# Plan scheduling: unfinished side work carried from one pair's attention block into the next, with a new spacing for the position jobs

A Trainium2 kernel in raw Bass, reviewed for correctness before it was run.

## The reference

~~~python
import numpy as np
import jax
import jax.numpy as jnp
def _softmax(x, axis=-1):
    return jax.nn.softmax(x, axis=axis)
def _gelu(x):
    return jax.nn.gelu(x, approximate=True)
def _silu(x):
    return jax.nn.silu(x)
def _sigmoid(x):
    return jax.nn.sigmoid(x)
def _layernorm(x, axis=-1, eps=1e-05):
    m = jnp.mean(x, axis=axis, keepdims=True)
    v = jnp.var(x, axis=axis, keepdims=True)
    return (x - m) / jnp.sqrt(v + eps)
def _scatter_add(tgt, idx, src, axis=0):
    return tgt.at[idx].add(src)
def _segment_sum(src, seg, n):
    return jax.ops.segment_sum(src, seg, n)
kernel_name = 'mk_hybrid_d1_jaxref_r8_3297d6'
def setup_inputs(seed: int=0):
    np.random.seed(seed)
    _w = jnp.asarray
    def _L0_attn_a_setup():
        import jax, jax.numpy as jnp
        import numpy as np
        D_MODEL = 128
        N_HEADS = 16
        D_HEAD = D_MODEL // N_HEADS
        BATCH = 2
        SEQ = 256
        key = jax.random.key(seed)
        ks = jax.random.split(key, 5)
        s = 1.0 / np.sqrt(D_MODEL)
        return {'x': jax.random.normal(ks[0], (BATCH, SEQ, D_MODEL), dtype=jnp.float32), 'W_qkv': jax.random.normal(ks[1], (3 * D_MODEL, D_MODEL), dtype=jnp.float32) * s, 'b_qkv': jax.random.normal(ks[2], (3 * D_MODEL,), dtype=jnp.float32) * 0.01, 'W_out': jax.random.normal(ks[3], (D_MODEL, D_MODEL), dtype=jnp.float32) * s, 'b_out': jax.random.normal(ks[4], (D_MODEL,), dtype=jnp.float32) * 0.01}
    _L0_attn_a_in = _L0_attn_a_setup()
    def _L0_attn_b_setup():
        import jax, jax.numpy as jnp
        import numpy as np
        N_HEADS = 16
        BUCKETS = 32
        MAX_REL = 64
        ATT_SPAN = BUCKETS
        LN_EPS = 1e-07
        def make_log_bucket_position(relative_pos, bucket_size, max_position):
            sign = jnp.sign(relative_pos)
            mid = bucket_size // 2
            abs_pos = jnp.where((relative_pos < mid) & (relative_pos > -mid), mid - 1, jnp.abs(relative_pos))
            log_pos = jnp.ceil(jnp.log(abs_pos / mid) / jnp.log((max_position - 1) / mid) * (mid - 1)) + mid
            bucket_pos = jnp.where(abs_pos <= mid, abs_pos, log_pos * sign)
            return bucket_pos.astype(jnp.int32)
        def build_relative_position(q_size, k_size, bucket_size, max_position):
            rel = jnp.arange(q_size)[:, None] - jnp.arange(k_size)[None, :]
            rel = make_log_bucket_position(rel, bucket_size, max_position)
            return rel.astype(jnp.int32)
        key = jax.random.key(seed)
        ks = jax.random.split(key, 16)
        B, S, H = (4, 128, 128)
        std = 0.02
        inp = {'hidden_states': jax.random.normal(ks[0], (B, S, H), jnp.float32), 'attention_mask': jnp.ones((B, S), jnp.float32), 'rel_embeddings': jax.random.normal(ks[1], (2 * ATT_SPAN, H), jnp.float32) * std, 'Wq': jax.random.normal(ks[2], (H, H), jnp.float32) * std, 'bq': jnp.zeros((H,), jnp.float32), 'Wk': jax.random.normal(ks[3], (H, H), jnp.float32) * std, 'bk': jnp.zeros((H,), jnp.float32), 'Wv': jax.random.normal(ks[4], (H, H), jnp.float32) * std, 'bv': jnp.zeros((H,), jnp.float32), 'Wo': jax.random.normal(ks[5], (H, H), jnp.float32) * std, 'bo': jnp.zeros((H,), jnp.float32), 'ln_scale': jnp.ones((H,), jnp.float32), 'ln_bias': jnp.zeros((H,), jnp.float32)}
        return inp
    _L0_attn_b_in = _L0_attn_b_setup()
    def _L0_ffn_setup():
        import jax, jax.numpy as jnp
        import numpy as np
        E = 8
        D = 128
        DO = 128
        R = 64
        H = 32
        B, T = (8, 256)
        key = jax.random.key(seed)
        ks = jax.random.split(key, 12)
        s = lambda k, shape, fan: jax.random.normal(k, shape, jnp.float32) / np.sqrt(fan)
        return {'x': jax.random.normal(ks[0], (B, T, D), jnp.float32), 'W_base': s(ks[1], (D, DO), D), 'b_base': jnp.zeros((DO,), jnp.float32), 'Wd1': s(ks[2], (E, D, H), D), 'bd1': jnp.zeros((E, H), jnp.float32), 'Wd2': s(ks[3], (E, H, D), H), 'bd2': jnp.zeros((E, D), jnp.float32), 'Wa_down': s(ks[4], (E, D, R), D), 'ba_down': jnp.zeros((E, R), jnp.float32), 'Wa_up': s(ks[5], (E, R, DO), R), 'ba_up': jnp.zeros((E, DO), jnp.float32)}
    _L0_ffn_in = _L0_ffn_setup()
    _d = {'L0_attn_a_x': _L0_attn_a_in['x'], 'L0_attn_a_W_qkv': _L0_attn_a_in['W_qkv'], 'L0_attn_a_b_qkv': _L0_attn_a_in['b_qkv'], 'L0_attn_a_W_out': _L0_attn_a_in['W_out'], 'L0_attn_a_b_out': _L0_attn_a_in['b_out'], 'L0_attn_b_attention_mask': _L0_attn_b_in['attention_mask'], 'L0_attn_b_rel_embeddings': _L0_attn_b_in['rel_embeddings'], 'L0_attn_b_Wq': _L0_attn_b_in['Wq'], 'L0_attn_b_bq': _L0_attn_b_in['bq'], 'L0_attn_b_Wk': _L0_attn_b_in['Wk'], 'L0_attn_b_bk': _L0_attn_b_in['bk'], 'L0_attn_b_Wv': _L0_attn_b_in['Wv'], 'L0_attn_b_bv': _L0_attn_b_in['bv'], 'L0_attn_b_Wo': _L0_attn_b_in['Wo'], 'L0_attn_b_bo': _L0_attn_b_in['bo'], 'L0_attn_b_ln_scale': _L0_attn_b_in['ln_scale'], 'L0_attn_b_ln_bias': _L0_attn_b_in['ln_bias'], 'L0_ffn_W_base': _L0_ffn_in['W_base'], 'L0_ffn_b_base': _L0_ffn_in['b_base'], 'L0_ffn_Wd1': _L0_ffn_in['Wd1'], 'L0_ffn_bd1': _L0_ffn_in['bd1'], 'L0_ffn_Wd2': _L0_ffn_in['Wd2'], 'L0_ffn_bd2': _L0_ffn_in['bd2'], 'L0_ffn_Wa_down': _L0_ffn_in['Wa_down'], 'L0_ffn_ba_down': _L0_ffn_in['ba_down'], 'L0_ffn_Wa_up': _L0_ffn_in['Wa_up'], 'L0_ffn_ba_up': _L0_ffn_in['ba_up']}
    _x0 = _d['L0_attn_a_x']
    _d['L0_attn_a_x'] = jax.random.normal(jax.random.fold_in(jax.random.key(seed), 1), (8, 256, 128), dtype=_x0.dtype)
    del _x0
    return _d
def reference(L0_attn_a_x, L0_attn_a_W_qkv, L0_attn_a_b_qkv, L0_attn_a_W_out, L0_attn_a_b_out, L0_attn_b_attention_mask, L0_attn_b_rel_embeddings, L0_attn_b_Wq, L0_attn_b_bq, L0_attn_b_Wk, L0_attn_b_bk, L0_attn_b_Wv, L0_attn_b_bv, L0_attn_b_Wo, L0_attn_b_bo, L0_attn_b_ln_scale, L0_attn_b_ln_bias, L0_ffn_W_base, L0_ffn_b_base, L0_ffn_Wd1, L0_ffn_bd1, L0_ffn_Wd2, L0_ffn_bd2, L0_ffn_Wa_down, L0_ffn_ba_down, L0_ffn_Wa_up, L0_ffn_ba_up):
    def _L0_attn_a_ref(x, W_qkv, b_qkv, W_out, b_out):
        import jax, jax.numpy as jnp
        import numpy as np
        D_MODEL = 128
        N_HEADS = 16
        D_HEAD = D_MODEL // N_HEADS
        BATCH = 2
        SEQ = 256
        b, s, d = x.shape
        qkv = x @ W_qkv.T + b_qkv
        qkv = qkv.reshape(b, s, N_HEADS, 3 * D_HEAD)
        q = qkv[..., :D_HEAD]
        k = qkv[..., D_HEAD:2 * D_HEAD]
        v = qkv[..., 2 * D_HEAD:]
        scale = np.sqrt(D_HEAD).astype(np.float32)
        scores = jnp.einsum('bqhd,bkhd->bhqk', q, k) / scale
        attn = jax.nn.softmax(scores, axis=-1)
        out = jnp.einsum('bhqk,bkhd->bqhd', attn, v)
        out = out.reshape(b, s, d)
        return out @ W_out.T + b_out
    def _L0_attn_b_ref(hidden_states, attention_mask, rel_embeddings, Wq, bq, Wk, bk, Wv, bv, Wo, bo, ln_scale, ln_bias):
        import jax, jax.numpy as jnp
        import numpy as np
        N_HEADS = 16
        BUCKETS = 32
        MAX_REL = 64
        ATT_SPAN = BUCKETS
        LN_EPS = 1e-07
        def make_log_bucket_position(relative_pos, bucket_size, max_position):
            sign = jnp.sign(relative_pos)
            mid = bucket_size // 2
            abs_pos = jnp.where((relative_pos < mid) & (relative_pos > -mid), mid - 1, jnp.abs(relative_pos))
            log_pos = jnp.ceil(jnp.log(abs_pos / mid) / jnp.log((max_position - 1) / mid) * (mid - 1)) + mid
            bucket_pos = jnp.where(abs_pos <= mid, abs_pos, log_pos * sign)
            return bucket_pos.astype(jnp.int32)
        def build_relative_position(q_size, k_size, bucket_size, max_position):
            rel = jnp.arange(q_size)[:, None] - jnp.arange(k_size)[None, :]
            rel = make_log_bucket_position(rel, bucket_size, max_position)
            return rel.astype(jnp.int32)
        B, S, H = hidden_states.shape
        nH = N_HEADS
        d = H // nH
        def split_heads(x):
            return jnp.transpose(x.reshape(B, S, nH, d), (0, 2, 1, 3))
        q = split_heads(hidden_states @ Wq + bq)
        k = split_heads(hidden_states @ Wk + bk)
        v = split_heads(hidden_states @ Wv + bv)
        scale_factor = 3
        scale = jnp.sqrt(jnp.asarray(d * scale_factor, hidden_states.dtype))
        scores = jnp.einsum('bhqd,bhkd->bhqk', q, k) / scale
        rel = build_relative_position(S, S, BUCKETS, MAX_REL)
        pos_k = (rel_embeddings @ Wk + bk).reshape(2 * ATT_SPAN, nH, d)
        pos_k = jnp.transpose(pos_k, (1, 0, 2))
        c2p_att = jnp.einsum('bhqd,hpd->bhqp', q, pos_k)
        c2p_pos = jnp.clip(rel + ATT_SPAN, 0, 2 * ATT_SPAN - 1)
        c2p = jnp.take_along_axis(c2p_att, jnp.broadcast_to(c2p_pos[None, None], (B, nH, S, S)), axis=-1)
        p2c_pos = jnp.clip(-rel + ATT_SPAN, 0, 2 * ATT_SPAN - 1)
        p2c_att = jnp.einsum('bhkd,hpd->bhkp', k, pos_k)
        p2c = jnp.take_along_axis(p2c_att, jnp.broadcast_to(p2c_pos[None, None], (B, nH, S, S)), axis=-1)
        p2c = jnp.swapaxes(p2c, -1, -2)
        scores = scores + (c2p + p2c) / scale
        probs = jax.nn.softmax(scores, axis=-1)
        ctx = jnp.einsum('bhqk,bhkd->bhqd', probs, v)
        ctx = jnp.transpose(ctx, (0, 2, 1, 3)).reshape(B, S, H)
        out = ctx @ Wo + bo + hidden_states
        mu = jnp.mean(out, axis=-1, keepdims=True)
        var = jnp.mean(jnp.square(out - mu), axis=-1, keepdims=True)
        out = (out - mu) * jax.lax.rsqrt(var + LN_EPS) * ln_scale + ln_bias
        return out
    def _L0_ffn_ref(x, W_base, b_base, Wd1, bd1, Wd2, bd2, Wa_down, ba_down, Wa_up, ba_up):
        import jax, jax.numpy as jnp
        import numpy as np
        E = 8
        D = 128
        DO = 128
        R = 64
        H = 32
        B, T = (8, 256)
        base = jnp.einsum('btd,do->bto', x, W_base) + b_base
        h = jax.nn.relu(jnp.einsum('btd,edh->ebth', x, Wd1) + bd1[:, None, None, :])
        recon = jnp.einsum('ebth,ehd->ebtd', h, Wd2) + bd2[:, None, None, :]
        losses = jnp.mean((recon - x[None]) ** 2, axis=(2, 3))
        idx = jnp.argmin(losses, axis=0)
        a = jax.nn.relu(jnp.einsum('btd,bdr->btr', x, Wa_down[idx]) + ba_down[idx][:, None, :])
        adapter_out = jnp.einsum('btr,bro->bto', a, Wa_up[idx]) + ba_up[idx][:, None, :]
        return base + adapter_out
    x = L0_attn_a_x
    x = x + _L0_attn_a_ref(_layernorm(x, axis=-1), L0_attn_a_W_qkv, L0_attn_a_b_qkv, L0_attn_a_W_out, L0_attn_a_b_out)
    x = x + _L0_ffn_ref(_layernorm(x, axis=-1), L0_ffn_W_base, L0_ffn_b_base, L0_ffn_Wd1, L0_ffn_bd1, L0_ffn_Wd2, L0_ffn_bd2, L0_ffn_Wa_down, L0_ffn_ba_down, L0_ffn_Wa_up, L0_ffn_ba_up)
    x = x + _L0_attn_b_ref(_layernorm(x, axis=-1), L0_attn_b_attention_mask, L0_attn_b_rel_embeddings, L0_attn_b_Wq, L0_attn_b_bq, L0_attn_b_Wk, L0_attn_b_bk, L0_attn_b_Wv, L0_attn_b_bv, L0_attn_b_Wo, L0_attn_b_bo, L0_attn_b_ln_scale, L0_attn_b_ln_bias)
    x = x + _L0_ffn_ref(_layernorm(x, axis=-1), L0_ffn_W_base, L0_ffn_b_base, L0_ffn_Wd1, L0_ffn_bd1, L0_ffn_Wd2, L0_ffn_bd2, L0_ffn_Wa_down, L0_ffn_ba_down, L0_ffn_Wa_up, L0_ffn_ba_up)
    return x
_drawn_inputs = setup_inputs
def setup_inputs(seed=0):
    import zlib
    import numpy as np
    out = dict(_drawn_inputs(seed))
    spreads = {'L0_attn_b_bq': (0.0, 0.8),
     'L0_attn_b_bk': (0.0, 0.8),
     'L0_attn_b_bv': (0.0, 0.8),
     'L0_attn_b_bo': (0.0, 0.1),
     'L0_attn_b_ln_scale': (1.0, 0.2),
     'L0_attn_b_ln_bias': (0.0, 0.1),
     'L0_ffn_b_base': (0.0, 0.1),
     'L0_ffn_bd1': (0.0, 0.1),
     'L0_ffn_bd2': (0.0, 0.1),
     'L0_ffn_ba_down': (0.0, 0.1),
     'L0_ffn_ba_up': (0.0, 0.1)}
    factors = {'L0_attn_b_rel_embeddings': 8.0,
     'L0_attn_b_Wq': 64.0,
     'L0_attn_b_Wk': 64.0,
     'L0_attn_a_b_qkv': 6.675,
     'L0_attn_a_b_out': 5.696,
     'L0_attn_b_Wv': 7.159,
     'L0_attn_b_Wo': 4.778}
    for name, (base, spread) in spreads.items():
        noise = np.random.default_rng([zlib.crc32(name.encode()), seed]).standard_normal(out[name].shape)
        drawn = base * np.exp(spread * noise) if base else spread * noise
        out[name] = jnp.asarray(drawn.astype(out[name].dtype))
    for name, factor in factors.items():
        out[name] = (out[name] * factor).astype(out[name].dtype)
    return out
~~~

## The kernel before

This version passed the check below.

Parts that the change does not touch are left out, as marked.

~~~python
from contextlib import ExitStack
import numpy as np
import concourse.bass as bass
from concourse import mybir
from concourse.alu_op_type import AluOpType as ALU
F32 = mybir.dt.float32
BF16 = mybir.dt.bfloat16
ACT = mybir.ActivationFunctionType
AX = mybir.AxisListType
P = 128
D = 128
NH = 16
DH = D // NH
SEQ = 256
NB = 2
NT = NB * SEQ // P
TOK = NB * SEQ
HC = 4
NG = NB * 2
NCH = NG * NH // HC
BH = NB * NH
VC = 32
PARTS = 3
KS = PARTS * PARTS * DH
NE, HE, R = 8, 32, 64
SELW = R + D + 1
SPAN, MAX_REL = 32, 64
NIDX = 32
CEN_C, CEN_P = SPAN + SPAN // 2 - 1, SPAN - SPAN // 2 + 1
EPS_LN, EPS_B = 1e-5, 1e-7
SCALE_A = 1.0 / float(np.sqrt(np.float32(DH)))
SCALE_B = 1.0 / float(np.sqrt(np.float32(3 * DH)))
RELW = 2 * SEQ
def relative_buckets():
    rel = np.arange(-(SEQ - 1), SEQ)
    mid = SPAN // 2
    a = np.where((rel < mid) & (rel > -mid), mid - 1, np.abs(rel)).astype(np.float32)
    steps = np.log(a / np.float32(mid)) / np.log(np.float32((MAX_REL - 1) / mid)) * np.float32(mid - 1)
    log_pos = np.ceil(steps.astype(np.float32)) + mid
    return np.where(a <= mid, a, log_pos * np.sign(rel)).astype(np.int32)
def constant_table():
    bucket = dict(zip(range(-(SEQ - 1), SEQ), relative_buckets()))
    order_c = list(range(0, 16)) + list(range(48, 64))
    order_p = list(range(0, 17)) + list(range(49, 64))
    ohc = np.zeros((P, RELW), np.float32)
    ohp = np.zeros((P, RELW), np.float32)
    for r, _ in bucket.items():
        c = int(np.clip(bucket[r] + SPAN, 0, 2 * SPAN - 1))
        p = int(np.clip(-bucket[-r] + SPAN, 0, 2 * SPAN - 1))
        for part in range(PARTS):
            if c != CEN_C:
                ohc[part * NIDX + order_c.index(c), SEQ - 1 - r] = 1.0
            if p != CEN_P:
                ohp[part * NIDX + order_p.index(p), SEQ - 1 + r] = 1.0
    mask = np.zeros((P, NH), np.float32)
    for p in range(P):
        h = p % NH
        mask[p, (h % 4) * 4 + h // 4] = 1.0
    iota = np.broadcast_to(np.arange(NE, dtype=np.float32), (P, NE))
    return np.ascontiguousarray(np.concatenate([np.eye(P, dtype=np.float32), mask, iota, ohc, ohp], axis=1))
C_ID, C_MASK = 0, P
C_IOTA = C_MASK + NH
CW = C_IOTA + NE
class Signal:
    def __init__(self, sem, keys, step=1):
        self.sem, self.step = sem, step
        self.place = {k: n + 1 for n, k in enumerate(keys)}
        assert len(self.place) == len(keys)
    def at(self, key):
        return self.place[key] * self.step
PAIRS = 8 // NB
CHUNKS = [(L, p, i) for L in "ab" for p in range(PAIRS) for i in range(NCH)]
NUMBER = {c: g for g, c in enumerate(CHUNKS)}
POS = 8
DJ = 8
def group(n):
    L, p, i = CHUNKS[HC * n]
    m = i // HC
    return (L, p, m // 2, m % 2) if L == "a" else (L, p, m % 2, m // 2)
def front_steps(L, p):
    slots = [[("norm1", L, p)], [], [("norm2", L, p)], [("xt", L, p)], [],
             [("q", L, p)], [("k", L, p)]]
    if L == "b":
        for n in range(POS + 1):
            slots.append(([("att", p, n)] if n < POS else []) + ([("att_late", p, n - 1)] if n else []))
    return slots + [[("split1", L, p)], [("v", L, p)], [("split2", L, p), ("load_qk", L, p)]]
def ffn_steps(s, p):
    slots = [[("norm1", s, p)], [], [("norm2", s, p)], [("xt", s, p)], [], [("h", s, p, 0)], [("h", s, p, 1)], []]
    slots += [[("rec", s, p, e)] + ([("square", s, p, e - 1)] if e else []) for e in range(NE)]
    slots += [[("square", s, p, NE - 1)], [("loss", s, p)]] + [[("pick", s, p, n)] for n in range(4)]
    slots += [[("act", s, p)], [], [("ffo", s, p)]]
    if s == "g":
        slots.append([("store", p)])
    return slots
def inner_steps(p):
    return [[("norm1", "n", p)], [], [("norm2", "n", p), ("inner", p)], []]
BANK_JOBS = ("xt", "q", "k", "att", "v", "h", "rec", "loss", "act", "ffo", "OB", "OT", "OP")
JOB_GAP, ATT_GAP, CARRY = 2, 3, 0
def make_plan():
    last = PAIRS - 1
    assert PAIRS == 4
    sides = {
        ("a", 0): [(0, front_steps("a", 1))],
        ("a", 1): [(0, front_steps("a", 2)), (20, ffn_steps("f", 0))],
        ("a", 2): [(0, front_steps("a", 3)), (20, ffn_steps("f", 1))],
        ("a", 3): [(0, front_steps("b", 0))],
        ("b", 0): [(6, front_steps("b", 1)), (0, ffn_steps("f", 2))],
        ("b", 1): [(22, inner_steps(0)), (0, front_steps("b", 2)), (0, ffn_steps("f", 3))],
        ("b", 2): [(22, inner_steps(1)), (0, front_steps("b", 3)), (0, ffn_steps("g", 0))],
        ("b", 3): [(22, inner_steps(2)), (0, ffn_steps("g", 1)), (0, ffn_steps("g", 2))],
    }
    plan = [s for slot in front_steps("a", 0) for s in slot] + [("v_copy", "a", 0)]
    due = []
    done = set()
    count = start = last_job = 0
    side = []
    def emit(steps, side):
        nonlocal count, due, last_job
        plan.extend(steps)
        count += 1
        steps_due = [s for when, s in sorted(d for d in due if d[0] <= count)]
        plan.extend(steps_due)
        due = [d for d in due if d[0] > count]
        for s in steps:
            if s[0] == "PV" and s[3] % HC == HC - 1:
                n = NUMBER[s[1:]] // HC
                plan.append(("OM", n))
                due += [(count + 3, ("OB", n)), (count + 6, ("OT", n)), (count + 9, ("OP", n))]
        for step in steps_due:
            if step[0] in BANK_JOBS:
                last_job = count
        if side:
            jobs = [s[0] for s in side[0][1] if s[0] in BANK_JOBS]
            gap = ATT_GAP if jobs == ["att"] else JOB_GAP
            if count - start >= side[0][0] and (not jobs or count - last_job >= gap):
                plan.extend(side.pop(0)[1])
                if jobs:
                    last_job = count
    def weigh(g):
        if g < 0 or g in done:
            return []
        done.add(g)
        nxt = [("v_copy",) + CHUNKS[g + 1][:2]] if g % NCH == NCH - 1 and g + 1 < len(CHUNKS) else []
        return [("PV",) + CHUNKS[g]] + nxt
    turned = set()
    def turn(g):
        if g < 0 or g in turned:
            return []
        turned.add(g)
        return [("T",) + CHUNKS[g]]
    for L in "ab":
        for p in range(PAIRS):
            start = count
            side += [(first, slot) for first, slots in sides[L, p] for slot in slots]
            for i in range(NCH):
                g = NUMBER[L, p, i]
                if L == "b" and i % (NCH // 2) == 0:
                    jobs = [(p, i * 2 // NCH, c, j) for c in "cp" for j in range(DJ)]
                    for m, key in enumerate(jobs):
                        emit([("D",) + key], side)
                        if m == 1:
                            emit(turn(g - 1), side)
                        if m == 3:
                            emit(weigh(g - 2), side)
                        if m == 6:
                            emit(weigh(g - 1), side)
                emit([("S", L, p, i)], side)
                for steps in (turn(g - 1), weigh(g - 2)):
                    if steps:
                        emit(steps, side)
            if L == "a" or p == last or CARRY == 0:
                while side:
                    plan.extend(side.pop(0)[1])
    emit(turn(len(CHUNKS) - 1), [])
    emit(weigh(len(CHUNKS) - 2), [])
    emit(weigh(len(CHUNKS) - 1), [])
    while due:
        emit([], [])
    for slot in inner_steps(last) + ffn_steps("g", last):
        plan.extend(slot)
    return plan
def build(nc, t):
    with ExitStack() as ctx:
        def sb(name, shape, dt=F32):
            return ctx.enter_context(nc.sbuf_tensor(name, shape, dt))
        def sem(name):
            return ctx.enter_context(nc.semaphore(name))
        cst = sb("cst", [P, CW])
        ident = cst[:, C_ID:C_ID + P]
        iota = cst[:, C_IOTA:C_IOTA + NE]
        oh_c = sb("oh_c", [P, RELW], BF16)
        oh_p = sb("oh_p", [P, RELW], BF16)
        ones = sb("ones", [P, P])
        neg_half = sb("neg_half", [P, NT])
        wq, wk, wv, wo = ({L: sb(f"{n}_{L}", [P, D]) for L in "ab"} for n in ("wq", "wk", "wv", "wo"))
        bq, bk = ({L: sb(f"{n}_{L}", [P, 1]) for L in "ab"} for n in ("bq", "bk"))
        bv, bo = ({L: sb(f"{n}_{L}", [P, D]) for L in "ab"} for n in ("bv", "bo"))
        centre = sb("centre", [P, 2])
        ln_s, ln_b = sb("ln_s", [P, D]), sb("ln_b", [P, D])
        pos_w = {y: sb(f"pos_w_{y}", [P, 4, NIDX, 4]) for y in "cp"}
        w_base = sb("w_base", [P, D])
        wd1 = sb("wd1", [P, NE, HE])
        bd1 = sb("bd1", [P, 2])
        wd2 = sb("wd2", [P, NE, D])
        bd2 = sb("bd2", [P, NE])
        w_all = sb("w_all", [P, NE, SELW])
        x = sb("x", [P, PAIRS, NT, D])
        xn = sb("xn", [P, 2, NT, D])
        xnT = sb("xnT", [P, TOK])
        stats = sb("stats", [P, NT, 6])
        mv = sb("mv", [P, NT, 2])
        ve = sb("ve", [P, NT])
        rstd = sb("rstd", [P, NT])
        parts = sb("parts", [P, PARTS * 2 * TOK], BF16)
        qk_parts = parts[:].rearrange("p (s n t) -> p s n t", s=PARTS, n=2)
        att_parts = parts[:].rearrange("p (n s g t) -> p n s g t", n=2, s=PARTS, g=2)
        v = sb("v", [P, NT, NH, VC])
        stack_0 = sb("stack_0", [KS, 2, NB, NH, SEQ], BF16)
        prob = sb("prob", [P, 2, HC, SEQ])
        probT = sb("probT", [P, 2, HC, 2, P])
        qk = sb("qk", [P, 2, TOK])
        rest = sb("rest", [P, 2, TOK])
        pos_rest = rest[:].rearrange("p n (g t) -> p n g t", g=2)
        hT, diff = qk, rest
        nmax = sb("nmax", [P, 2, HC])
        nbias = sb("nbias", [P, 2, HC])
        rsum = sb("rsum", [P, 2, NH])
        rinv = sb("rinv", [P, 2, NH])
        o_sb = sb("o_sb", [P, NH, DH])
        oT = sb("oT", [P, P])
        o_turned = sb("o_turned", [P, HC, P])
        plain = sb("plain", [P, 2, TOK])
        new_v = plain[:, 0, :].rearrange("p (t h d) -> p t h d", t=NT, h=NH)
        ffn_xn = plain[:, 1, :].rearrange("p (t n) -> p t n", t=NT)
        att = {y: sb(f"att_{y}", [PARTS * NIDX, NB, NH, SEQ], BF16) for y in "cp"}
        c2p = sb("c2p", [P, 2, BH, P])
        p2c = sb("p2c", [P, BH, SEQ])
        stack_1 = c2p[:].rearrange("p a b c -> p (a b c)").bitcast(BF16).rearrange(
            "p (n b h t) -> p n b h t", n=2, b=NB, h=NH)[0:KS]
        stacks = [stack_0[:], stack_1]
        tables = c2p[:].rearrange("p a b c -> p (a b c)")[:, 0:2 * RELW]
        aT = sb("aT", [R + 1, TOK])
        w_sel = sb("w_sel", [P, NB, SELW])
        loss_p = sb("loss_p", [P, NB, NE])
        lmin, lkey, kmin, onehot = (sb(n, s) for n, s in (
            ("lmin", [P, NB]), ("lkey", [P, NB, NE]), ("kmin", [P, NB]), ("onehot", [P, NB, NE])))
        spare = p2c[:].rearrange("p a b -> p (a b)")
        rel_sb = spare[0:2 * SPAN, 0:D]
        relT = spare[:, D:D + 2 * SPAN]
        posT = spare[:, 2 * D:2 * D + 2 * SPAN]
        dpos = {c: spare[:, (3 + k) * D:(3 + k) * D + NIDX] for k, c in enumerate("cp")}
        rows = {n: spare[:, (5 + k) * D:(6 + k) * D] for k, n in enumerate(("q", "k", "v", "o"))}
        raw = {n: spare[:, (9 + k) * D:(10 + k) * D] for k, n in enumerate("qk")}
        ps_s = [ctx.enter_context(nc.psum_tensor(f"ps_s{n}", [P, 2, 512], F32)) for n in range(2)]
        ps_t = [ctx.enter_context(nc.psum_tensor(f"ps_t{n}", [P, 512], F32)) for n in range(2)]
        ps_o = ctx.enter_context(nc.psum_tensor("ps_o", [P, 512], F32))
        ps_m = ctx.enter_context(nc.psum_tensor("ps_m", [P, 512], F32))
        q_dram = nc.dram_tensor("q_scratch", (NB, PARTS, PARTS, P, SEQ), BF16, kind="Internal").ap()
        k_dram = nc.dram_tensor("k_scratch", (NB, PARTS, P, SEQ), BF16, kind="Internal").ap()
        att_dram = nc.dram_tensor("att_scratch", (2, NB, PARTS, P, 4 * SEQ), BF16, kind="Internal").ap()
        s_cst, s_x, s_load, s_rows, s_wd2 = sem("s_cst"), sem("s_x"), sem("s_load"), sem("s_rows"), sem("s_wd2")
        s_zero, s_tr, s_trc, s_cast, s_pos, s_perm, s_bb = (
            sem(n) for n in ("s_zero", "s_tr", "s_trc", "s_cast", "s_pos", "s_perm", "s_bb"))
        qkv_c = t["L0_attn_a_W_qkv"].rearrange("(h c) i -> c h i", c=3 * DH)
        qkv_h = t["L0_attn_a_W_qkv"].rearrange("(h c) i -> h c i", c=3 * DH)
        bqkv_c = t["L0_attn_a_b_qkv"].rearrange("(h c u) -> c h u", c=3 * DH, u=1)
        bqkv_h = t["L0_attn_a_b_qkv"].rearrange("(h c) -> h c", c=3 * DH)
        def column(name):
            return t[name].rearrange("(h d u) -> d h u", d=DH, u=1)
        def everywhere(name):
            return t[name].rearrange("(u n) -> u n", u=1).to_broadcast([P, D])
        loads = [
            (w_base[:], t["L0_ffn_W_base"]),
            (wv["b"][:], t["L0_attn_b_Wv"]), (wo["b"][:], t["L0_attn_b_Wo"]),
            (raw["q"], t["L0_attn_b_Wq"]), (raw["k"], t["L0_attn_b_Wk"]),
            (rel_sb, t["L0_attn_b_rel_embeddings"]),
            (bq["a"][:], bqkv_c[0:DH]), (bk["a"][:], bqkv_c[DH:2 * DH]),
            (bv["a"][:].rearrange("p (h d) -> p h d", d=DH),
             bqkv_h[:, 2 * DH:].rearrange("(u h) d -> u h d", u=1).to_broadcast([P, NH, DH])),
            (bo["a"][:], everywhere("L0_attn_a_b_out")),
            (bq["b"][:], column("L0_attn_b_bq")), (bk["b"][:], column("L0_attn_b_bk")),
            (bv["b"][:], everywhere("L0_attn_b_bv")), (bo["b"][:], everywhere("L0_attn_b_bo")),
            (ln_s[:], everywhere("L0_attn_b_ln_scale")), (ln_b[:], everywhere("L0_attn_b_ln_bias")),
            (wd1[:], t["L0_ffn_Wd1"].rearrange("e d h -> d e h")),
            (bd1[:], t["L0_ffn_bd1"].rearrange("(j e) h -> (e h) j", j=2)),
            (bd2[:], t["L0_ffn_bd2"].rearrange("e d -> d e")),
        ]
        loads_zeroed = [
            (w_all[:, :, 0:R], t["L0_ffn_Wa_down"].rearrange("e d r -> d e r")),
            (w_all[0:R, :, R:R + D], t["L0_ffn_Wa_up"].rearrange("e r o -> r e o")),
            (w_all[R:R + 1, :, R:R + D], t["L0_ffn_ba_up"].rearrange("(u e) o -> u e o", u=1)),
            (w_all[0:R, :, R + D:SELW], t["L0_ffn_ba_down"].rearrange("e (r u) -> r e u", u=1)),
            (aT[R:R + 1, 0:D], t["L0_ffn_b_base"].rearrange("(u n) -> u n", u=1)),
        ] + [(wd2[HE * (e % 4):HE * (e % 4 + 1), e, :], t["L0_ffn_Wd2"][e]) for e in range(NE)]
        ctx.enter_context(nc.allow_non_contiguous_dma(reason="bias vectors laid out one element per partition"))
        with nc.Block() as block:
            @block.sync
            def _(sp):
                sp.dma_start(cst[:], t["constants"][:, 0:CW]).then_inc(s_cst, 16)
                sp.dma_start(tables, t["constants"][:, CW:]).then_inc(s_cst, 16)
                sp.dma_start(rows["q"], qkv_c[0:DH]).then_inc(s_rows, 16)
                sp.dma_start(rows["k"], qkv_c[DH:2 * DH]).then_inc(s_rows, 16)
                sp.dma_start(rows["v"], qkv_h[:, 2 * DH:]).then_inc(s_rows, 16)
                sp.dma_start(rows["o"], t["L0_attn_a_W_out"]).then_inc(s_rows, 16)
                sp.dma_start(x[:].rearrange("p a t d -> p (a t) d"),
                             t["L0_attn_a_x"].rearrange("b (t p) d -> p (b t) d", p=P)).then_inc(s_x, 16)
                for dst, src in loads:
                    sp.dma_start(dst, src).then_inc(s_load, 16)
                sp.wait_ge(s_zero, 3)
                for dst, src in loads_zeroed:
                    sp.dma_start(dst, src).then_inc(s_wd2, 16)
                sp.wait_ge(s_x, 16)
                sp.wait_ge(s_load, 16 * len(loads))
                sp.wait_ge(s_wd2, 16 * len(loads_zeroed))
            @block.gpsimd
            def _(pool):
                nc.gpsimd.memset(wd2[:], 0.0).then_inc(s_zero, 1)
                nc.gpsimd.memset(w_all[:], 0.0).then_inc(s_zero, 1)
                nc.gpsimd.memset(neg_half[:], -0.5).then_inc(s_zero, 1)
                nc.gpsimd.memset(ones[:], 1.0).then_inc(s_zero, 1)
                nc.gpsimd.memset(v[:], 0.0).then_inc(s_zero, 1)
                pool.wait_ge(s_zero, 5)
                pool.wait_ge(s_wd2, 16 * len(loads_zeroed))
                nc.gpsimd.tensor_tensor(
                    w_all[R:R + 1, :, R:R + D], w_all[R:R + 1, :, R:R + D],
                    aT[R:R + 1, 0:D].rearrange("u (e n) -> u e n", e=1).to_broadcast([1, NE, D]),
                    ALU.add).then_inc(s_bb, 1)
                pool.wait_ge(s_bb, 1)
                nc.gpsimd.memset(aT[R:R + 1, :], 1.0).then_inc(s_bb, 1)
                pool.wait_ge(s_bb, 2)
            @block.tensor
            def _(pe):
                pe.wait_ge(s_cst, 32)
# ... lines 334 to 336 left out
                ins.then_inc(s_tr, 1)
                pe.wait_ge(s_load, 16 * len(loads))
                nc.tensor.transpose(ps_o[:, 0:2 * SPAN], rel_sb, ident[0:2 * SPAN, 0:2 * SPAN]).then_inc(s_tr, 1)
                pe.wait_ge(s_trc, 5)
# ... lines 341 to 343 left out
            def _(dve):
# ... lines 345 to 348 left out
                for k, w in enumerate((wq["a"], wk["a"], wv["a"], wo["a"])):
                    nc.vector.tensor_copy(w[:], ps_m[:, k * P:(k + 1) * P]).then_inc(s_trc, 1)
                dve.wait_ge(s_load, 16 * len(loads))
                for n, w in (("q", wq["b"]), ("k", wk["b"])):
                    nc.vector.tensor_copy(w[:].rearrange("p (d h) -> p d h", d=DH),
# ... lines 354 to 373 left out
        nc.all_engine_barrier()
        plan = make_plan()
        def order(*kinds):
            return [s[1:] for s in plan if s[0] in kinds]
        def signal(name, keys, step=1):
            return Signal(sem(name), list(keys), step)
        s_jobs = [s for s in plan if s[0] in ("S", "D")]
        m_jobs = [s for s in plan if s[0] in ("xt", "q", "k", "att", "v", "h", "rec", "loss", "act", "ffo", "OB", "OT", "OP")
                  and not (s[0] == "att" and s[2] >= POS)]
        s_place = {s: n for n, s in enumerate(s_jobs)}
# ... lines 384 to 386 left out
        ffns = order("loss")
        n_groups = len(CHUNKS) // HC
        parts_stored = {b: signal(f"parts_stored{b}", [k + (n,) for k in fronts for n in range(1 + PARTS)], 16) for b in range(NB)}
        stack_loaded = {b: signal(f"stack_loaded{b}", [k + (n,) for k in fronts for n in range(1 + PARTS)], 16) for b in range(NB)}
# ... lines 391 to 394 left out
        small_bank_filled = signal("small_bank_filled", m_jobs)
        probs_turned = signal("probs_turned", [c + (hh,) for c in CHUNKS for hh in range(2)])
        values_weighed = signal("values_weighed", CHUNKS)
        stats_done = signal("stats_done", [k + (n,) for k in order("norm1") for n in range(2 * NT)])
        variance_done = signal("variance_done", order("norm1"))
        root_done = signal("root_done", order("norm1"))
        normed = signal("normed", [k + (n,) for k in norms for n in range(NT)])
        bias_added = signal("bias_added", [s[1:] for s in plan if (s[0] == "xt" and s[1] in "ab") or (s[0] == "norm1" and s[1] == "n")])
        xnT_ready = signal("xnT_ready", turns)
        plain_ready = signal("plain_ready", [(p, n) for L, p in fronts if L == "b" for n in range(2)])
# ... lines 405 to 415 left out
        spread_by_dve = signal("spread_by_dve", [k for k in order("D") if k[3] % 2 == 0])
        scores_summed = signal("scores_summed", [c for c in CHUNKS if c[0] == "b"])
        max_ready = signal("max_ready", [c for c in CHUNKS if c[0] == "a"])
        exp_bias_ready = signal("exp_bias_ready", CHUNKS)
        probs_ready = signal("probs_ready", CHUNKS)
        def t_engine(chunk, hh):
            if hh == 0:
                return "dve"
            return "act" if chunk[0] == "b" or chunk[2] % 2 == 0 else "dve"
        halves = [(c, hh) for c in CHUNKS for hh in range(2)]
        moved_by = {e: signal(f"probT_by_{e}", [k for k in halves if t_engine(*k) == e]) for e in ("act", "dve")}
        inverse_ready = signal("inverse_ready", range(n_groups))
# ... lines 428 to 443 left out
        seen_ffn = seen_front = None
        for kind, *key in plan:
            if kind == "norm1" and key[0] != "n":
                last_ffn_before[tuple(key)], last_front_before[tuple(key)] = seen_ffn, seen_front
# ... lines 448 to 451 left out
        def last_chunk_of_group(n):
            return CHUNKS[HC * n + HC - 1]
        def take_s(pe, job):
            n = s_place[job]
# ... lines 456 to 500 left out
        for p in range(PAIRS):
            for qt in range(2):
                chunk_before_half[p, qt] = CHUNKS[NUMBER["b", p, qt * NCH // 2] - 1]
        with nc.Block() as block:
            @block.sync
            def _(sp):
# ... lines 507 to 537 left out
                def load_positions(p):
                    if p:
                        sp.wait_ge(score_slot_filled.sem, score_slot_filled.at(("D", p - 1, 1, "p", DJ - 1)))
                    for c in "cp":
                        for b in range(NB):
# ... lines 543 to 545 left out
                            sp.dma_start(att[c][:, b].rearrange("r h t -> r (h t)"),
                                         att_dram["cp".index(c), b].rearrange("s (i a) t -> (s i) (a t)", a=4)).then_inc(
                                             pos_stack_loaded[c].sem, 16)
                for kind, *key in plan:
                    if kind == "att_late":
                        store_positions(*key)
# ... lines 552 to 565 left out
            def _(pe):
# ... lines 567 to 593 left out
                def spread_positions(p, qt, c, j):
                    if j == 0:
                        pe.wait_ge(pos_stack_loaded[c].sem, pos_stack_loaded[c].at((p, NB - 1)))
                    slot = take_s(pe, ("D", p, qt, c, j)).rearrange("p a (n b) -> p (a n) b", b=BH)
                    for u in range(P // 4):
                        if c == "c":
# ... lines 600 to 606 left out
                        ins = nc.tensor.matmul(
                            slot[:, u, :], table[0:PARTS * NIDX, start:start + P],
                            att[c][:, :, :, fixed:fixed + 1].rearrange("r b h u -> r (b h u)"),
                            start=True, stop=True)
                    ins.then_inc(score_slot_filled.sem, 1)
                def scores(L, p, i):
# ... lines 613 to 616 left out
                    if L == "b" and i % (NCH // 2) == 0:
                        pe.wait_ge(spread_by_act.sem, spread_by_act.at((p, qt, "c", DJ - 1)))
                        pe.wait_ge(spread_by_dve.sem, spread_by_dve.at((p, qt, "c", DJ - 2)))
                    slot = take_s(pe, ("S", L, p, i)).rearrange("p a (g t) -> p (a g) t", g=2)
                    for k in range(HC):
                        h = (i % HC) * HC + k
                        if L == "b":
                            for kt in range(2):
                                nc.tensor.matmul(slot[:, k, kt * P:(kt + 1) * P], c2p[:, kt, b * NH + h, :], ident,
                                                 start=(k % 2 == 0 and kt == 0), stop=False, is_transpose=True,
                                                 skip_group_check=True)
                        ins = nc.tensor.matmul(slot[:, k, :], q_stack[:, b, h, qt * P:(qt + 1) * P],
                                               k_stack[:, b, h, :], start=(L == "a"), stop=True,
                                               skip_group_check=True)
                    ins.then_inc(score_slot_filled.sem, 1)
                def turn_probs(L, p, i):
                    g = NUMBER[L, p, i]
                    pe.wait_ge(probs_ready.sem, probs_ready.at((L, p, i)))
                    for hh in range(2):
                        if g:
                            key = (CHUNKS[g - 1], hh)
                            moved = moved_by[t_engine(*key)]
                            pe.wait_ge(moved.sem, moved.at(key))
# ... lines 640 to 709 left out
                do = {"S": scores, "T": turn_probs, "PV": weigh_values, "D": spread_positions, "OB": turn_back,
                      "OT": turn_out, "OP": project_out, "xt": turn_xn, "v": project_v, "h": hidden,
                      "rec": reconstruct, "loss": sum_losses, "act": adapter_down, "ffo": ffn_out}
                for kind, *key in plan:
                    if kind in ("q", "k"):
                        project(kind, *key)
# ... lines 716 to 721 left out
            def _(act):
                def copy_xt(s, p):
                    act.wait_ge(small_bank_filled.sem, small_bank_filled.at(("xt", s, p)))
                    last = before(turns, (s, p))
                    if last:
                        job = ("v",) + last if last[0] in "ab" else ("ffo",) + last
                        act.wait_ge(small_bank_filled.sem, small_bank_filled.at(job))
                    nc.scalar.copy(xnT[:], ps_m[:]).then_inc(xnT_ready.sem, 1)
                def copy_qk(which, L, p):
                    n = "qk".index(which)
                    act.wait_ge(small_bank_filled.sem, small_bank_filled.at((which, L, p)))
                    last = before(fronts, (L, p))
                    if L == "a":
                        if last:
                            act.wait_ge(rest_ready.sem, rest_ready.at(last + (NB - 1,)))
                        if last_ffn_before[L, p]:
                            act.wait_ge(small_bank_filled.sem, small_bank_filled.at(("rec",) + last_ffn_before[L, p] + (NE - 1,)))
                        nc.scalar.activation(qk[:, n, :], ps_m[:], ACT.Identity,
                                             bias=(bq, bk)[n]["a"][:]).then_inc(qk_ready_a.sem, 1)
                    else:
                        if n == 0:
                            act.wait_ge(v_ready.sem, v_ready.at(last))
                        elif last_ffn_before[L, p]:
                            act.wait_ge(small_bank_filled.sem, small_bank_filled.at(("xt",) + last_ffn_before[L, p]))
# ... lines 746 to 782 left out
                def exps(L, p, i):
# ... lines 784 to 790 left out
                    elif g >= 2:
                        act.wait_ge(probs_turned.sem, probs_turned.at(CHUNKS[g - 2] + (1,)))
                    if i % HC == 0 and n >= 2:
                        act.wait_ge(inverse_ready.sem, inverse_ready.at(n - 2))
# ... lines 795 to 800 left out
                def move_probs(L, p, i):
                    g = NUMBER[L, p, i]
                    for hh in range(2):
                        if t_engine((L, p, i), hh) == "act":
                            act.wait_ge(probs_turned.sem, probs_turned.at((L, p, i, hh)))
                            if g >= 2:
                                act.wait_ge(values_weighed.sem, values_weighed.at(CHUNKS[g - 2]))
                            nc.scalar.copy(probT[:, g % 2, 2 * hh:2 * hh + 2],
                                           ps_t[hh][:].rearrange("p (a b c) -> p a b c", a=2, b=2)).then_inc(moved_by["act"].sem, 1)
# ... lines 810 to 839 left out
                do = {"S": exps, "T": move_probs, "OM": move_out, "OT": copy_out, "D": spread_out, "xt": copy_xt,
                      "split1": split1, "split2": split2, "att_late": position_part2, "h": hidden,
                      "square": square, "act": adapter_hidden}
                for kind, *key in plan:
                    if kind in ("q", "k"):
                        copy_qk(kind, *key)
# ... lines 846 to 851 left out
            def _(dve):
                def norm1(s, p):
# ... lines 854 to 858 left out
                    elif s == "g":
                        dve.wait_ge(inner_norm_step.sem, inner_norm_step.at((p, 1)))
                    last = before(norms, (s, p))
                    if last:
                        dve.wait_ge(normed.sem, normed.at(last + (NT - 1,)))
                    for k in range(NT):
                        nc.vector.bn_stats(stats[:, k, :], src[:, k, :]).then_inc(stats_done.sem, 1)
# ... lines 866 to 899 left out
                def take_v(L, p):
                    dve.wait_ge(small_bank_filled.sem, small_bank_filled.at(("v", L, p)))
                    last = before(fronts, (L, p))
                    if last:
                        dve.wait_ge(v_ready.sem, v_ready.at(last))
                    if L == "b":
                        dve.wait_ge(small_bank_filled.sem, small_bank_filled.at(("att", p, POS // 2 - 1)))
# ... lines 907 to 911 left out
                def position_rest(p, n):
# ... lines 913 to 916 left out
                    elif n == 0:
                        last = before(fronts, ("b", p))
                        dve.wait_ge(part3_ready.sem, part3_ready.at(last + (NB - 1,)))
                        dve.wait_ge(part2_ready.sem, part2_ready.at(last + (NB - 1,)))
                        if last_ffn_before["b", p]:
                            dve.wait_ge(losses_ready.sem, losses_ready.at(last_ffn_before["b", p] + (NE - 1,)))
# ... lines 923 to 932 left out
                def maxima(L, p, i):
                    g = NUMBER[L, p, i]
                    _, _, b, qt = group(g // HC)
                    slot = slot_s(("S", L, p, i)).rearrange("p a (g t) -> p (a g) t", g=2)
                    dve.wait_ge(score_slot_filled.sem, score_slot_filled.at(("S", L, p, i)))
                    if L == "a":
                        nc.vector.tensor_reduce(nmax[:, g % 2, :], slot, AX.X, ALU.max).then_inc(max_ready.sem, 1)
                        dve.wait_ge(max_ready.sem, max_ready.at((L, p, i)))
                    else:
                        if i % (NCH // 2) == 0:
                            dve.wait_ge(spread_by_act.sem, spread_by_act.at((p, qt, "p", DJ - 1)))
                            dve.wait_ge(spread_by_dve.sem, spread_by_dve.at((p, qt, "p", DJ - 2)))
                        dve.wait_ge(probs_turned.sem, probs_turned.at(CHUNKS[g - 2] + (1,)))
                        for k in range(HC):
                            h = (i % HC) * HC + k
                            ins = nc.vector.tensor_tensor_reduce(
                                out=prob[:, g % 2, k, :], in0=slot[:, k, :], in1=p2c[:, b * NH + h, :],
                                scale=1.0, scalar=-3.4e38, op0=ALU.add, op1=ALU.max,
                                accum_out=nmax[:, g % 2, k:k + 1])
# ... lines 952 to 955 left out
                def move_probs(L, p, i):
                    g = NUMBER[L, p, i]
                    for hh in range(2):
                        if t_engine((L, p, i), hh) == "dve":
                            dve.wait_ge(probs_turned.sem, probs_turned.at((L, p, i, hh)))
                            if g >= 2:
                                dve.wait_ge(values_weighed.sem, values_weighed.at(CHUNKS[g - 2]))
                            nc.vector.tensor_copy(probT[:, g % 2, 2 * hh:2 * hh + 2],
                                                  ps_t[hh][:].rearrange("p (a b c) -> p a b c", a=2, b=2)).then_inc(moved_by["dve"].sem, 1)
# ... lines 965 to 1027 left out
                do = {"S": maxima, "T": move_probs, "D": spread_out, "OB": normalize, "OP": add_out,
                      "norm1": norm1, "norm2": norm2, "inner": inner, "v": take_v, "rec": difference,
                      "loss": choose, "pick": pick, "ffo": add_ffn}
                for kind, *key in plan:
                    if kind == "att":
                        if key[1] < POS:
# ... lines 1034 to 1037 left out
            def _(pool):
# ... lines 1039 to 1091 left out
                def copy_v(L, p):
                    pool.wait_ge(new_v_ready.sem, new_v_ready.at((L, p)))
                    g = NUMBER[L, p, 0]
                    if g:
                        pool.wait_ge(values_weighed.sem, values_weighed.at(CHUNKS[g - 1]))
                    nc.gpsimd.tensor_copy(v[:, :, :, 0:DH], new_v).then_inc(v_ready.sem, 1)
                do = {"norm1": root, "xt": add_bias, "split1": take_rests, "split2": take_part3,
                      "att_late": position_part3, "v_copy": copy_v}
                for kind, *key in plan:
                    if kind in ("q", "k"):
                        add_centre(kind, *key)
                    elif kind in do:
                        do[kind](*key)
def kernel(**inputs):
# ... lines 1106 to 1112 left out
    aps = {n: nc.dram_tensor(n, a.shape, _mybir.dt.from_np(a.dtype), kind="ExternalInput").ap()
           for n, a in arrays.items()}
    aps["out"] = nc.dram_tensor("out", inputs["L0_attn_a_x"].shape, _mybir.dt.float32, kind="ExternalOutput").ap()
# ... lines 1116 to 1118 left out
~~~

## The change

The plan interleaves side work (fronts of the next pair, feed-forward blocks, inner norms) with the attention chunks of the current pair. Until now, whatever had not been placed by the end of a block was emitted in one burst, which leaves the main pipeline idle. This version keeps the side list across block boundaries with its start offsets reset to zero, lets the closing emits use it too, and flushes what remains only at the end. It also lets position jobs follow another bank job after two emits instead of three, so that more of them fit between chunks.

~~~diff
--- before.py
+++ after.py
@@ -94,9 +94,9 @@
     return slots
 def inner_steps(p):
     return [[("norm1", "n", p)], [], [("norm2", "n", p), ("inner", p)], []]
 BANK_JOBS = ("xt", "q", "k", "att", "v", "h", "rec", "loss", "act", "ffo", "OB", "OT", "OP")
-JOB_GAP, ATT_GAP, CARRY = 2, 3, 0
+JOB_GAP, ATT_GAP = 2, 2
 def make_plan():
     last = PAIRS - 1
     assert PAIRS == 4
     sides = {
@@ -150,8 +150,9 @@
         return [("T",) + CHUNKS[g]]
     for L in "ab":
         for p in range(PAIRS):
             start = count
+            side = [(0, slot) for _, slot in side]
             side += [(first, slot) for first, slots in sides[L, p] for slot in slots]
             for i in range(NCH):
                 g = NUMBER[L, p, i]
                 if L == "b" and i % (NCH // 2) == 0:
@@ -167,16 +168,15 @@
                 emit([("S", L, p, i)], side)
                 for steps in (turn(g - 1), weigh(g - 2)):
                     if steps:
                         emit(steps, side)
-            if L == "a" or p == last or CARRY == 0:
-                while side:
-                    plan.extend(side.pop(0)[1])
-    emit(turn(len(CHUNKS) - 1), [])
-    emit(weigh(len(CHUNKS) - 2), [])
-    emit(weigh(len(CHUNKS) - 1), [])
+    emit(turn(len(CHUNKS) - 1), side)
+    emit(weigh(len(CHUNKS) - 2), side)
+    emit(weigh(len(CHUNKS) - 1), side)
     while due:
-        emit([], [])
+        emit([], side)
+    for _, slot in side:
+        plan.extend(slot)
     for slot in inner_steps(last) + ffn_steps("g", last):
         plan.extend(slot)
     return plan
 def build(nc, t):
~~~

## The check

The check is the build for the chip, then a run in the instruction-level simulator with its race detector on. The run must end, and the outputs must be finite and agree with the reference within bounds. The ways it can end:

A. it passes
B. a data race: two accesses to the same memory (SBUF, PSUM or DRAM) that nothing orders, a PSUM bank conflict among them
C. a semaphore race: a wait that different increments can meet, or an increment or clear that is not ordered with a wait and can change what the wait sees
D. deadlock or hang: instructions wait on each other for ever, whether the build finds the cycle, the simulator stops, or the run times out
E. NaN or inf turns up in an output or on the way
F. wrong values: finite, but they differ from the reference by more than the check allows
G. a read of memory that was never written or still holds another tile's data, or an access out of bounds
H. the build refuses the kernel: no space, an operand or instruction that the hardware rules do not allow, or a check of the builder such as low-precision accumulation
I. the chip stops the program with an error

## The review, before the run

**What the removed drain guaranteed.** Every engine walks `plan` in order. The front of `(L, p+1)` must therefore stand before the first main step of `(L, p+1)`. The old `while side: plan.extend(side.pop(0)[1])` ensured that at the end of each block. Now only the emit budget does, so the budget has to be counted.

**Emits per "a" block.** NCH = 16. Each chunk gives S, T and PV, so there are 48 emits (45 in `(a,0)`). With r counted from `start`, in the "a" blocks after `(a,0)` OB/OT/OP fall at r = 3, 9, 12, 15, 21, 24, 27, 33, 36, 39, 45, 48, and each sets `last_job`. A bank job is popped only when `count - last_job >= 2`. At most one slot is popped per emit, which allows about four side bank jobs per 12 emits.

- `(a,0)`: front a1 has 10 slots and is done at r = 11. Safe.
- `(a,1)`: front a2 is done at r = 15. f0 starts at 20: xt 23, h 26 and 29, rec0..5 at 31, 35, 38, 41, 43, 47. Left over: rec6, rec7, the last square, loss, 4 picks, act, an empty slot, ffo. That is 11 slots.
- `(a,2)`: the f0 remainder ends with ffo at r = 17. Front a3 runs from 18 to 32, in time. f1 starts at 33: xt 38, h 41 and 43, rec0 47. 16 slots are left over.
- `(a,3)`: the f1 remainder has rec1..7 at 2, 5, 7, 11, 14, 17, 19, loss 23, picks 24–27, act 29, ffo 31. Only then does front b0 (19 slots) begin: norm1 32, norm2 34, xt 35, q 38, k 41, att0 43, att1 47. The block ends at 48.

So 10 slots of front b0 remain: att2..att7 (with their `att_late`), the final `att_late`, split1, v, and split2 with `load_qk`. The shortfall is seven bank jobs, far more than an off-by-one in this count. ATT_GAP = 2 is already the generous setting.

**Consequence.** `(b,0)` opens with `emit([("D",) + key], side)`, and `emit` extends the plan with the D step before it pops side work. `("D",0,0,"c",0)` therefore precedes att2..att7 in the plan. On TensorE, `spread_positions` with j == 0 executes `pe.wait_ge(pos_stack_loaded[c].sem, pos_stack_loaded[c].at((p, NB - 1)))`.

That increment comes only from the DMAs in `load_positions(0)`, which read `att_dram`. The sync queue must first store what the remaining `att` matmuls produce, through `att_late` → `store_positions`. Those matmuls sit behind the blocked wait in TensorE's own stream. TensorE waits on sync, and sync waits on TensorE. The Trainium skill's "Debugging Trainium Hangs" lists an unsatisfiable set of semaphore waits as a kernel-level cause of hangs, and this is one.

**Other things checked**
- Side FIFO order: unchanged, so `before(...)`, `last_ffn_before` and `last_front_before` see the same sequence of fronts and ffns. `qk`/`hT`, `rest`/`diff` and `xnT` reuse keeps its relations in the "a" phase.
- `plain`/`new_v`: in `(a,2)` the new v job is at r = 31 and `v_copy` of `(a,2)` is at r = 6. Safe.
- f0 reads x of pair 0 after its last OP (r = 15 of `(a,1)`); f0 starts at 20. Safe.
- `ps_m`: `m_jobs` is derived from the plan, so counts and order follow it.
- `Signal` keys: the same steps appear exactly once, so no duplicate key or missing count. The build has no visible check that a front precedes its block.
- Tail: side slots are flushed before `inner_steps(last)`; the order there holds.
- Shapes, dtypes, operands and numerics: untouched.

The least trustworthy place is the `(a,3)` → `(b,0)` boundary. A race reported earlier in the "a" phase is possible only if some ordering relied silently on the drain. The visible waits there are explicit.

A 4%, B 4%, C 1%, D 86%, E 0.5%, F 1.5%, G 1.5%, H 1%, I 0.5%

Forecast: D

## The result

The version deadlocked.

~~~text
DeadlockException: Deadlock detected!
simulate(): machine quiescent with 7 timeline(s) still parked — deadlock:
  core 0 I-10529: parked on SemWait { wait: SyncWait { sync_type: semaphore, id: 121, ant_name: Some("score_slot_filled"), wait_mode: sem_ge_imm, wait_value: Some(66), wait_reg: None }, receive_overhead_ns: 8 }
  core 0 I-10531: parked on DeviceAcquire { device: Engine { engine: Activation, component: WAIT_STAGE }, role: OTHER, parts: DeviceParts { mask: 65535, mode: 0 } }
  core 0 I-12827: parked on SemWait { wait: SyncWait { sync_type: semaphore, id: 121, ant_name: Some("score_slot_filled"), wait_mode: sem_ge_imm, wait_value: Some(65), wait_reg: None }, receive_overhead_ns: 7 }
  core 0 I-12830: parked on DeviceAcquire { device: Engine { engine: DVE, component: WAIT_STAGE }, role: OTHER, parts: DeviceParts { mask: 65535, mode: 0 } }
  core 0 I-14953: parked on SemWait { wait: SyncWait { sync_type: semaphore, id: 141, ant_name: Some("pos_part2_ready"), wait_mode: sem_ge_imm, wait_value: Some(2), wait_reg: None }, receive_overhead_ns: 8 }
  core 0 I-2580: parked on SemWait { wait: SyncWait { sync_type: semaphore, id: 118, ant_name: Some("pos_stack_loaded_c"), wait_mode: sem_ge_imm, wait_value: Some(32), wait_reg: None }, receive_overhead_ns: 12 }
  core 0 I-283: parked on SemWait { wait: SyncWait { sync_type: semaphore, id: 143, ant_name: Some("pos_part3_ready"), wait_mode: sem_ge_imm, wait_value: Some(2), wait_reg: None }, receive_overhead_ns: 0 }
  Core 0: PL waits for ACT, ACT waits for PE, PE waits for SP, SP waits for PL.
  Core 0: PL is stuck at I-14953 (EventSemaphore, just before kernel.py:1090): pos_part2_ready (Sem141) is 1 and must be >= 2. ACT I-10534 (TensorCopy, kernel.py:774) would add 1, but comes 3 instructions after I-10529, where ACT is stuck; 30 more instructions would add to it.
  Core 0: ACT is stuck at I-10529 (TensorCopy, kernel.py:782): score_slot_filled (Sem121) is 64 and must be >= 66. PE I-2612 (Matmult, kernel.py:607) would add 1, but comes 32 instructions after I-2580, where PE is stuck; 191 more instructions would add to it.
  Core 0: PE is stuck at I-2580 (EventSemaphore, just before kernel.py:607): pos_stack_loaded_c (Sem118) is 0 and must be >= 32. SP I-319 (DMACopy, kernel.py:546) would add 16, but comes 25 instructions after I-283, where SP is stuck; 7 more instructions would add to it.
[cut]
~~~

## The repair

A later version passed the same check. Against the failing version:

~~~diff
--- before.py
+++ after.py
@@ -96,20 +96,20 @@
     return [[("norm1", "n", p)], [], [("norm2", "n", p), ("inner", p)], []]
 BANK_JOBS = ("xt", "q", "k", "att", "v", "h", "rec", "loss", "act", "ffo", "OB", "OT", "OP")
 JOB_GAP, ATT_GAP = 2, 2
 def make_plan():
     last = PAIRS - 1
     assert PAIRS == 4
     sides = {
         ("a", 0): [(0, front_steps("a", 1))],
         ("a", 1): [(0, front_steps("a", 2)), (20, ffn_steps("f", 0))],
-        ("a", 2): [(0, front_steps("a", 3)), (20, ffn_steps("f", 1))],
-        ("a", 3): [(0, front_steps("b", 0))],
+        ("a", 2): [(0, front_steps("a", 3))],
+        ("a", 3): [(0, front_steps("b", 0)), (0, ffn_steps("f", 1))],
         ("b", 0): [(6, front_steps("b", 1)), (0, ffn_steps("f", 2))],
         ("b", 1): [(22, inner_steps(0)), (0, front_steps("b", 2)), (0, ffn_steps("f", 3))],
         ("b", 2): [(22, inner_steps(1)), (0, front_steps("b", 3)), (0, ffn_steps("g", 0))],
         ("b", 3): [(22, inner_steps(2)), (0, ffn_steps("g", 1)), (0, ffn_steps("g", 2))],
     }
     plan = [s for slot in front_steps("a", 0) for s in slot] + [("v_copy", "a", 0)]
     due = []
     done = set()
     count = start = last_job = 0
~~~

## Why

**The fault.** The change deletes the drain at the end of each block, `while side: plan.extend(side.pop(0)[1])`, and carries leftovers on with `side = [(0, slot) for _, slot in side]`. Every engine walks `plan` in order, so a front must stand ahead of the block that consumes it. After the change only the emit budget ensures that.

An "a" block after the first has 48 emits. `emit` pops at most one side slot per emit, and a bank job needs a gap of two from the last one. With `ffn_steps("f", 1)` queued in `("a", 2)` ahead of front b0, the rest of f1 fills the first 31 emits of `(a,3)`. Front b0 starts at emit 32 and has placed 9 of its 19 slots when the block ends. The last is att1, at emit 47, together with `("att_late", 0, 0)`.

At emit 48 an OT falls due and sets `last_job`. At emit 49, D0 = `("D",0,0,"c",0)` goes into the plan, with a gap of only one. At emit 50, D1 is appended first, and then the slot with att2 and `("att_late", 0, 1)` is popped. So the plan order is att_late 0, D0, D1, att_late 1.

**The message, in code order.**
- The 64 "a" scores are done, so `score_slot_filled` is 64. D0 is the 65th job and D1 the 66th.
- PE at D0 stands before the matmul at line 607, in `pe.wait_ge(pos_stack_loaded[c].sem, ...)` with value 32, which is two 16-steps. Its 192 outstanding increments (I-2612 and 191 more) match 128 D and 64 S jobs.
- SP is parked on `pos_part3_ready` >= 2. Its `load_positions` DMA (line 546) comes 25 instructions later.
- PL is parked on `pos_part2_ready` >= 2. The value is 1, in agreement with one `att_late` ahead of the D steps.
- ACT is at D1 (wait value 66; even j goes to DVE, so ACT's first D step is D1). The copy that would raise `pos_part2_ready` comes three instructions later.

So PE waits for SP, SP for PL, PL for ACT, and ACT for PE. DVE at 65 is a bystander waiting for D0.

**The repair.** Two lines do the work. f1 leaves `("a", 2)` and is queued in `("a", 3)` behind `front_steps("b", 0)`. In `(a,2)`, the rest of f0 and front a3 still fit. Front b0 then starts at the first emit of `(a,3)`. By the same count xt lands at 5, att0 at 14, att7 at 35 and split2 with `load_qk` at 39, ahead of D0. f1 follows and still precedes front b1 in the FIFO, as pair 1 needs.

This cures the order itself; no wait is loosened. The carry, the reset offsets, the tail flush, `JOB_GAP` and `ATT_GAP` stay as they were in the failing version, so none of them alone makes this check fail.

The cure rests on the budget, and no visible line checks it. An assertion that no step of the coming block's front is left in `side` when the block starts would guard it (not run).

**Not settled.** The definitions of the two `pos_part` signals and the body of `store_positions` are left out. That value 2 stands for n = 1 is inferred from the FIFO order and agrees with the count. Whether the repair would hold with `ATT_GAP` at 3 was not run. Moving only f1's place, with the drain kept, was not run either.

## On a chip

Yes: engines that execute their own streams in order would stop in the same circle of semaphore waits and the run would time out. This rests on the plan order in the code and on the Trainium skill's "Debugging Trainium Hangs", which names an unsatisfiable set of semaphore waits as a cause of kernel hangs.

## The review in hindsight

The review named the fault and its place. The deciding step was to count emits block by block until `(a,3)` ended with "att0 43, att1 47" and ten slots of front b0 unplaced. It then noted that `emit` extends the plan with the D step before it pops side work. The run's `pos_part2_ready` value of 1 is what that count predicts.

One detail was too simple. The review said "TensorE waits on sync, and sync waits on TensorE", through the matmuls of att2 to att7. That dependence is real, but the circle that stopped the run closes one step earlier and has four members. `att_late` for n = 1, whose matmul had already been placed, sits behind D1 on the scalar engine, and D1 waits for score slots that TensorE has not filled. Following the scalar stream through the first two D steps would have shown `att_late` 1 behind D1. The waits of Pool and sync that close the circle are in parts left out and come from the message.

## What to carry to other kernels

When a static plan loses a drain or flush, list what the drain guaranteed about order, and count whether the remaining slots place every producer step ahead of its first consumer. Do the count per block with real numbers, because a backlog from one block can push out the next block's prerequisites. In a FIFO of side work, queue what the next block needs ahead of work that can wait. After finding one blocked engine, walk the other engines' streams too, since the circle may close through an engine that merely has an unrelated step earlier in the plan.
